# A change to a kernel

A Trainium2 kernel in Tile. Each change is traced through the code before it is run; then its result is given, and at the end why.

## The inputs

The reference program's inputs, by name, type and shape:

~~~text
L0_attn_x: float32 [4, 512, 256]
L0_attn_wq: float32 [2048, 256]
L0_attn_wk: float32 [512, 256]
L0_attn_wv: float32 [512, 256]
L0_attn_wo: float32 [256, 2048]
L0_attn_key_weights: float32 [16]
L0_ffn_router_w: float32 [256, 8]
L0_ffn_router_b: float32 [8]
L0_ffn_expert_w: float32 [8, 256, 256]
L0_ffn_expert_b: float32 [8, 256]
L0_ffn_proj_w: float32 [256, 256]
L0_ffn_proj_b: float32 [256]
L0_ffn_norm_w: float32 [256]
~~~

## The kernel

This version passes the check below.

~~~python
import math
from contextlib import ExitStack
import concourse.bass as bass
import concourse.tile as tile
from concourse import mybir
from concourse.masks import make_causal_mask, make_identity
from concourse._compat import with_exitstack
F32 = mybir.dt.float32
AF = mybir.ActivationFunctionType
ALU = mybir.AluOpType
AX = mybir.AxisListType
P = 128
B = 4
S = 512
D = 256
H = 16
KV = 4
G = H // KV
HD = 128
E = 8
NC = D // P
NT = S // P
HALF = HD // 2
BL = 32
NB = P // BL
LN_EPS = 1e-5
RMS_EPS = 1e-6
LOWEST = -3.0e38
@with_exitstack
def macaron_kernel(ctx: ExitStack, tc: tile.TileContext, x, wq, wk, wv, wo, key_weights, router_w, router_b,
                   expert_w, expert_b, proj_w, proj_b, norm_w, cos, sin, ramp, out):
    nc = tc.nc
    const = ctx.enter_context(tc.tile_pool(name="const", bufs=1))
    work = ctx.enter_context(tc.tile_pool(name="work", bufs=2))
    small = ctx.enter_context(tc.tile_pool(name="small", bufs=3))
    psum = ctx.enter_context(tc.tile_pool(name="psum", bufs=2, space=bass.MemoryType.PSUM))
    xs = [const.tile([P, NT, D], F32, tag=f"x{b}", name=f"x{b}") for b in range(B)]
    rw = const.tile([P, NC, E], F32, tag="rw", name="rw")
    rb = const.tile([P, E], F32, tag="rb", name="rb")
    rmp = const.tile([P, E], F32, tag="rmp", name="rmp")
    ew = const.tile([P, NC, E * D], F32, tag="ew", name="ew")
    eb = const.tile([P, E * D], F32, tag="eb", name="eb")
    pw = const.tile([P, NC, D], F32, tag="pw", name="pw")
    pb = const.tile([P, D], F32, tag="pb", name="pb")
    nw = const.tile([P, D], F32, tag="nw", name="nw")
    wq_sb = const.tile([P, NC, H * HD], F32, tag="wq", name="wq_sb")
    wk_sb = const.tile([P, NC, KV * HD], F32, tag="wk", name="wk_sb")
    wv_sb = const.tile([P, NC, KV * HD], F32, tag="wv", name="wv_sb")
    wo_sb = const.tile([P, H, D], F32, tag="wo", name="wo_sb")
    kws = const.tile([P, H], F32, tag="kws", name="kws")
    cos_sb = const.tile([P, S], F32, tag="cos", name="cos_sb")
    sin_sb = const.tile([P, S], F32, tag="sin", name="sin_sb")
    def load_x(b):
        nc.sync.dma_start(xs[b], x[b * S : (b + 1) * S, :].rearrange("(t p) d -> p t d", p=P))
    load_x(0)
    nc.scalar.dma_start(rw, router_w.rearrange("(c p) e -> p c e", p=P))
    nc.scalar.dma_start(rb, router_b.partition_broadcast(P))
    nc.scalar.dma_start(rmp, ramp.partition_broadcast(P))
    ew_v = ew.rearrange("p c (e f) -> p c e f", f=D)
    for j in range(4):
        for c in range(NC):
            nc.sync.dma_start(
                ew_v[:, c, 2 * j : 2 * j + 2, :],
                expert_w[2 * j : 2 * j + 2, c * P : (c + 1) * P, :].rearrange("e p f -> p e f"),
            )
    nc.scalar.dma_start(eb, expert_b.rearrange("e f -> (e f)").partition_broadcast(P))
    nc.scalar.dma_start(pw, proj_w.rearrange("(c p) f -> p c f", p=P))
    nc.scalar.dma_start(pb, proj_b.partition_broadcast(P))
    nc.scalar.dma_start(nw, norm_w.partition_broadcast(P))
    for b in range(1, B):
        load_x(b)
    nc.sync.dma_start(wk_sb, wk.rearrange("(c p) n -> p c n", p=P))
    nc.sync.dma_start(wv_sb, wv.rearrange("(c p) n -> p c n", p=P))
    nc.sync.dma_start(cos_sb, cos)
    nc.sync.dma_start(sin_sb, sin)
    nc.sync.dma_start(kws, key_weights.partition_broadcast(P))
    nc.sync.dma_start(wq_sb, wq.rearrange("(c p) n -> p c n", p=P))
    nc.sync.dma_start(wo_sb, wo)
    ident = const.tile([P, P], F32, tag="ident", name="ident")
    make_identity(nc, ident)
    mask = const.tile([P, S], F32, tag="mask", name="mask")
    nc.gpsimd.memset(mask[:, : S - P], 0.0)
    make_causal_mask(nc, mask[:, S - P :], mask_val=LOWEST)
    mhalf = const.tile([P, NT], F32, tag="mhalf", name="mhalf")
    nc.gpsimd.memset(mhalf, -0.5)
    nc.gpsimd.tensor_scalar_mul(nw, nw, 0.5)
    nc.gpsimd.tensor_scalar_mul(kws, kws, 1.0 / math.sqrt(HD))
    def layernorm(b, xn, who):
        mv = small.tile([P, NT, 2], F32, tag="mv", name=f"mv_{who}")
        rstd = small.tile([P, NT], F32, tag="rstd", name=f"rstd_{who}")
        for t in range(NT):
            st = small.tile([P, nc.vector.BN_STATS_DIM], F32, tag="st", name=f"st_{who}_{t}")
            nc.vector.bn_stats(st, xs[b][:, t, :])
            nc.vector.bn_aggr(mv[:, t, :], st)
        nc.gpsimd.tensor_scalar_add(rstd, mv[:, :, 1], LN_EPS)
        nc.gpsimd.tensor_tensor(rstd, rstd, mhalf, ALU.pow)
        for t in range(NT):
            nc.vector.tensor_scalar(
                xn[:, t, :], xs[b][:, t, :], mv[:, t, 0:1], rstd[:, t : t + 1], ALU.subtract, ALU.mult
            )
    def transposed(xn, who, tag, bufs):
        xnT = work.tile([P, NC, S], F32, tag=tag, name=f"xnT_{who}", bufs=bufs)
        for c in range(NC):
            pt = psum.tile([P, S], F32, tag="pt", name=f"ptx_{who}_{c}")
            for t in range(NT):
                nc.tensor.transpose(pt[:, t * P : (t + 1) * P], xn[:, t, c * P : (c + 1) * P], ident)
            nc.scalar.copy(xnT[:, c, :], pt)
        return xnT
    def ffn_route(f, b, within=False):
        who = f"f{f}_{b}"
        xn = work.tile([P, NT, D], F32, tag="xf", name=f"xn_{who}", bufs=1)
        layernorm(b, xn, who)
        xnT = transposed(xn, who, "xfT", 1)
        pl = psum.tile([P, NT, E], F32, tag="pj", name=f"pl_{who}")
        for t in range(NT):
            for c in range(NC):
                nc.tensor.matmul(
                    pl[:, t, :], xnT[:, c, t * P : (t + 1) * P], rw[:, c, :], start=(c == 0), stop=(c == NC - 1)
                )
        def st8(n):
            return small.tile([P, NT, E], F32, tag=n, name=f"{n}_{who}", bufs=1)
        def st1(n):
            return small.tile([P, NT], F32, tag=n, name=f"{n}_{who}", bufs=1)
        def wide(a):
            return a.unsqueeze(2).to_broadcast([P, NT, E])
        ramp_b = rmp.unsqueeze(1).to_broadcast([P, NT, E])
        def pick(values, n):
            top, last = st1(f"top{n}"), st1(f"last{n}")
            hit = st8(f"hit{n}")
            nc.vector.tensor_reduce(top, values, AX.X, ALU.max)
            nc.vector.tensor_tensor(hit, values, wide(top), ALU.is_equal)
            nc.vector.tensor_tensor(hit, hit, ramp_b, ALU.mult)
            nc.vector.tensor_reduce(last, hit, AX.X, ALU.max)
            nc.vector.tensor_tensor(hit, hit, wide(last), ALU.is_equal)
            return top, hit
        lg, rest, fw = st8("lg"), st8("rest"), st8("fw")
        nc.vector.tensor_tensor(lg, pl, rb.unsqueeze(1).to_broadcast([P, NT, E]), ALU.add)
        top1, hit1 = pick(lg, 1)
        nc.vector.scalar_tensor_tensor(rest, hit1, LOWEST, lg, ALU.mult, ALU.add)
        top2, hit2 = pick(rest, 2)
        e2, w1 = st1("e2"), st1("w1")
        nc.vector.tensor_tensor(e2, top2, top1, ALU.subtract)
        nc.scalar.activation(e2, e2, AF.Exp)
        nc.vector.tensor_scalar_add(w1, e2, 1.0)
        nc.vector.reciprocal(w1, w1)
        if within:
            nc.vector.tensor_scalar_mul(w1, w1, 0.5)
        nc.vector.tensor_tensor(e2, e2, w1, ALU.mult)
        nc.vector.tensor_tensor(hit1, hit1, wide(w1), ALU.mult)
        nc.vector.tensor_tensor(hit2, hit2, wide(e2), ALU.mult)
        nc.vector.tensor_tensor(fw, hit1, hit2, ALU.add)
        for t in range(NT):
            nc.gpsimd.tensor_tensor(xn[:, t, :], xn[:, t, :], pb, ALU.add)
        return xn, xnT, fw
    def ffn_experts(f, b, t, routed, within):
        _, xnT, fw = routed
        who = f"f{f}_{b}_{t}"
        acc = work.tile([P, D], F32, tag="acc", name=f"acc_{who}")
        for j in range(E // 2):
            ph = psum.tile(
                [P, 2 * D], F32, tag="pt" if within else "sc", name=f"ph_{who}_{j}", bufs=2 if within else 3
            )
            for c in range(NC):
                nc.tensor.matmul(
                    ph, xnT[:, c, t * P : (t + 1) * P], ew[:, c, 2 * j * D : (2 * j + 2) * D],
                    start=(c == 0), stop=(c == NC - 1),
                )
            h = work.tile([P, 2 * D], F32, tag="h", name=f"h_{who}_{j}")
            nc.vector.tensor_tensor(h, ph, eb[:, 2 * j * D : (2 * j + 2) * D], ALU.add)
            s = work.tile([P, 2 * D], F32, tag="tb", name=f"s_{who}_{j}", bufs=3)
            if within:
                nc.scalar.activation(s, h, AF.Tanh, scale=0.5)
                nc.vector.scalar_tensor_tensor(s, s, 1.0, h, ALU.add, ALU.mult)
            else:
                nc.scalar.activation(s, h, AF.Silu)
            for i in range(2):
                e = 2 * j + i
                if e == 0:
                    nc.vector.tensor_scalar_mul(acc, s[:, :D], fw[:, t, 0:1])
                else:
                    nc.vector.scalar_tensor_tensor(
                        acc, s[:, i * D : (i + 1) * D], fw[:, t, e : e + 1], acc, ALU.mult, ALU.add
                    )
        return acc
    def ffn_finish(f, b, t, routed, acc):
        xn, _, _ = routed
        who = f"f{f}_{b}_{t}"
        pt = psum.tile([P, NC, P], F32, tag="pt", name=f"ptc_{who}")
        for c in range(NC):
            nc.tensor.transpose(pt[:, c, :], acc[:, c * P : (c + 1) * P], ident)
        accT = work.tile([P, NC, P], F32, tag="accT", name=f"accT_{who}", bufs=1)
        nc.scalar.copy(accT, pt)
        po = psum.tile([P, D], F32, tag="pj", name=f"po_{who}")
        for c in range(NC):
            nc.tensor.matmul(po, accT[:, c, :], pw[:, c, :], start=(c == 0), stop=(c == NC - 1))
        y = xn[:, t, :]
        nc.vector.tensor_tensor(y, po, xn[:, t, :], ALU.add)
        sq = work.tile([P, 2 * D], F32, tag="h", name=f"sq_{who}")[:, :D]
        ms = small.tile([P, 1], F32, tag="ms", name=f"ms_{who}")
        nc.scalar.activation(sq, y, AF.Square, accum_out=ms)
        nc.gpsimd.tensor_scalar(ms, ms, 1.0 / D, RMS_EPS, ALU.mult, ALU.add)
        nc.gpsimd.tensor_tensor(ms, ms, mhalf[:, 0:1], ALU.pow)
        nc.vector.scalar_tensor_tensor(y, y, ms, nw, ALU.mult, ALU.mult)
        nc.gpsimd.tensor_tensor(xs[b][:, t, :], xs[b][:, t, :], y, ALU.add)
        if f == 1:
            r = b * S + t * P
            nc.sync.dma_start(out[r : r + P, :], xs[b][:, t, :])
    def rope(dst, ps, who, scale=None):
        tb = work.tile([P, S], F32, tag="tb", name=f"tb_{who}", bufs=3)
        lo, hi = slice(0, HALF), slice(HALF, HD)
        for o, i, table, t in ((slice(0, HD), slice(0, HD), cos_sb, dst), (lo, hi, sin_sb, tb), (hi, lo, sin_sb, tb)):
            if scale is None:
                nc.vector.tensor_tensor(t[o, :], ps[i, :], table[i, :], ALU.mult)
            else:
                nc.vector.scalar_tensor_tensor(t[o, :], ps[i, :], scale[i, :], table[i, :], ALU.mult, ALU.mult)
        nc.gpsimd.tensor_tensor(dst, dst, tb, ALU.add)
    def attn_prepare(b):
        who = f"a{b}"
        xn = work.tile([P, NT, D], F32, tag="xn", name=f"xn_{who}", bufs=1)
        layernorm(b, xn, who)
        xnT = transposed(xn, who, "xnT", 2)
        v = work.tile([P, NT, KV * HD], F32, tag="v", name=f"v_{who}")
        for t in range(NT):
            pv = psum.tile([P, KV * HD], F32, tag="pj", name=f"pv_{who}_{t}")
            for c in range(NC):
                nc.tensor.matmul(
                    pv, xnT[:, c, t * P : (t + 1) * P], wv_sb[:, c, :], start=(c == 0), stop=(c == NC - 1)
                )
            nc.scalar.copy(v[:, t, :], pv)
        return xnT, v
    def projected(xnT, w, h, who):
        ps = psum.tile([P, S], F32, tag="pj", name=f"pp_{who}")
        for c in range(NC):
            nc.tensor.matmul(
                ps, w[:, c, h * HD : (h + 1) * HD], xnT[:, c, :], start=(c == 0), stop=(c == NC - 1)
            )
        return ps
    def attn_k(b, kv, prep):
        kT = work.tile([P, S], F32, tag="kT", name=f"kT_{b}_{kv}")
        rope(kT, projected(prep[0], wk_sb, kv, f"k_{b}_{kv}"), f"k_{b}_{kv}")
        return kT
    def attn_q(b, h, prep):
        qT = work.tile([P, S], F32, tag="qT", name=f"qT_{b}_{h}", bufs=2 * G)
        rope(qT, projected(prep[0], wq_sb, h, f"q_{b}_{h}"), f"q_{b}_{h}", kws[:, h : h + 1])
        return qT
    def attn_scores(b, kv, ts, qs, kT):
        who = f"{b}_{kv}_{ts[0]}"
        run = sum(t + 1 for t in ts) * G * BL
        turned = work.tile([P, NB, NT * G * BL], F32, tag="turned", name=f"turned_{who}")
        first = 0
        for t in ts:
            n = (t + 1) * P
            nm = small.tile([P, G], F32, tag="nm", name=f"nm_{who}_{t}")
            sums = small.tile([P, G], F32, tag="sums", name=f"sums_{who}_{t}")
            place = turned[:, :, first * G * BL : (first + t + 1) * G * BL]
            prs = []
            for i in range(G):
                ps = psum.tile([P, S], F32, tag="sc", name=f"ps_{who}_{t}_{i}", bufs=3)
                nc.tensor.matmul(ps[:, :n], qs[i][:, t * P : n], kT[:, :n], start=True, stop=True)
                nc.vector.tensor_tensor_reduce(
                    out=ps[:, :n], in0=ps[:, :n], in1=mask[:, S - n :], scale=-1.0, scalar=-LOWEST,
                    op0=ALU.add, op1=ALU.min, accum_out=nm[:, i : i + 1],
                )
                pr = work.tile([P, S], F32, tag="pr", name=f"pr_{who}_{t}_{i}", bufs=5)
                nc.scalar.activation(
                    pr[:, :n], ps[:, :n], AF.Exp, bias=nm[:, i : i + 1], scale=-1.0, accum_out=sums[:, i : i + 1]
                )
                prs.append(pr)
            nc.vector.reciprocal(sums, sums)
            for i, pr in enumerate(prs):
                nc.scalar.mul(pr[:, :n], pr[:, :n], sums[:, i : i + 1])
                nc.vector.transpose(
                    place.rearrange("p c (j g q) -> p g j c q", g=G, q=BL)[:, i],
                    pr[:, :n].rearrange("p (j c k) -> p j c k", c=NB, k=BL),
                )
            first += t + 1
        prT = work.tile([P, NB, NT * G * BL], F32, tag="prT", name=f"prT_{who}")
        for a in range(NB):
            for c in range(NB):
                nc.sync.dma_start(
                    prT[c * BL : (c + 1) * BL, a, :run], turned[a * BL : (a + 1) * BL, c, :run]
                )
        return prT
    def attn_values(b, kv, ts, prT, v):
        oTs = []
        first = 0
        for t in ts:
            who = f"{b}_{kv}_{t}"
            po = psum.tile([P, G * P], F32, tag="po", name=f"pa_{who}", bufs=1)
            for j in range(t + 1):
                nc.tensor.matmul(
                    po.rearrange("p (a r) -> p a r", a=NB), v[:, j, kv * HD : (kv + 1) * HD],
                    prT[:, :, (first + j) * G * BL : (first + j + 1) * G * BL], start=(j == 0), stop=(j == t),
                )
            first += t + 1
            oT = work.tile([P, G, P], F32, tag="oT", name=f"oT_{who}")
            nc.scalar.copy(
                oT.rearrange("p g (a q) -> p g a q", a=NB), po.rearrange("p (a g q) -> p g a q", a=NB, g=G)
            )
            oTs.append((b, kv, t, oT))
        return oTs
    def attn_out(b, kv, t, oT):
        pw_ = psum.tile([P, D], F32, tag="pj", name=f"pw_{b}_{kv}_{t}")
        for i in range(G):
            nc.tensor.matmul(
                pw_, oT[:, i, :], wo_sb[:, kv * G + i, :], start=(i == 0), stop=(i == G - 1)
            )
        nc.vector.tensor_tensor(xs[b][:, t, :], pw_, xs[b][:, t, :], ALU.add)
    def ffn_steps(f, b, within):
        routed = ffn_route(f, b, within)
        yield
        late = None
        for t in range(NT):
            acc = ffn_experts(f, b, t, routed, within)
            if late is not None:
                ffn_finish(f, b, t - 1, routed, late)
            late = acc
            yield
        ffn_finish(f, b, NT - 1, routed, late)
        yield
    PARTS = ((0, 1), (2,), (3,))
    NU = KV * len(PARTS)
    groups = [(b, kv) for b in range(B) for kv in range(KV)]
    units = [(g, ts) for g in range(len(groups)) for ts in PARTS]
    prep, kTs, qTs = {}, {}, {}
    def project(g, heads):
        if g >= len(groups):
            return
        b, kv = groups[g]
        for i in heads:
            if i == 0:
                kTs[g] = attn_k(b, kv, prep[b])
            qTs[g, i] = attn_q(b, kv * G + i, prep[b])
    prTs = {}
    def score(n):
        if n < len(units):
            g, ts = units[n]
            prTs[n] = attn_scores(*groups[g], ts, [qTs[g, i] for i in range(G)], kTs[g])
    for _ in ffn_steps(0, 0, False):
        pass
    prep[0] = attn_prepare(0)
    project(0, range(G))
    score(0)
    project(1, (0,))
    score(1)
    waiting = []
    behind = []
    for n, (g, ts) in enumerate(units):
        b, kv = groups[g]
        u = n % NU
        if u == 0 and b + 1 < B:
            behind.append(ffn_steps(0, b + 1, True))
        if u == 1 and b > 0:
            behind.append(ffn_steps(1, b - 1, True))
        if u == NU // 2 + 1 and b + 1 < B:
            prep[b + 1] = attn_prepare(b + 1)
        part = PARTS.index(ts)
        project(g + (2 if part == 2 else 1), ((1, 2), (3,), (0,))[part])
        score(n + 2)
        for w in waiting:
            attn_out(*w)
        waiting = attn_values(b, kv, ts, prTs.pop(n), prep[b][1])
        while behind:
            try:
                next(behind[0])
                break
            except StopIteration:
                behind.pop(0)
    for w in waiting:
        attn_out(*w)
    for steps in behind:
        for _ in steps:
            pass
    for _ in ffn_steps(1, B - 1, False):
        pass
def kernel(**inputs):
    import numpy as np
    import concourse.bacc as bacc
    from concourse.bass_utils import run_bass_kernel_spmd
    def given(name):
        return np.asarray(inputs["L0_" + name])
    def rows(a):
        return np.ascontiguousarray(a.T)
    inv_freq = np.float32(1.0) / np.power(np.float32(10000.0), np.arange(HALF, dtype=np.float32) / np.float32(HALF))
    ang = inv_freq[:, None] * np.arange(S, dtype=np.float32)[None, :]
    cos, sin = np.cos(ang), np.sin(ang)
    arrays = {
        "x": np.ascontiguousarray(given("attn_x").reshape(B * S, D)),
        "wq": rows(given("attn_wq")),
        "wk": rows(given("attn_wk")),
        "wv": rows(given("attn_wv")),
        "wo": np.ascontiguousarray(given("attn_wo").T.reshape(H, HD, D).transpose(1, 0, 2)),
        "key_weights": given("attn_key_weights"),
        "router_w": given("ffn_router_w"),
        "router_b": given("ffn_router_b"),
        "expert_w": given("ffn_expert_w"),
        "expert_b": given("ffn_expert_b"),
        "proj_w": given("ffn_proj_w"),
        "proj_b": given("ffn_proj_b"),
        "norm_w": given("ffn_norm_w"),
        "cos": np.concatenate([cos, cos]).astype(np.float32),
        "sin": np.concatenate([sin, -sin]).astype(np.float32),
        "ramp": np.arange(E, 0, -1).astype(np.float32),
    }
    nc = bacc.Bacc("TRN2", target_bir_lowering=False, num_devices=1)
    args = [
        nc.dram_tensor(f"in_{name}_dram", a.shape, mybir.dt.from_np(a.dtype), kind="ExternalInput").ap()
        for name, a in arrays.items()
    ]
    out = nc.dram_tensor("out_0_dram", (B * S, D), F32, kind="ExternalOutput").ap()
    with tile.TileContext(nc) as tc:
        macaron_kernel(tc, *args, out)
    r = run_bass_kernel_spmd(nc, [{f"in_{name}_dram": a for name, a in arrays.items()}], core_ids=[0])
    return r.results[0]["out_0_dram"].reshape(B, S, D)
~~~

## The check

Each version is built for the chip and then run in the instruction-level simulator with its race detector on. The run must end, and the outputs must be finite and agree with the reference within bounds. A version can fail by a data race, a semaphore race, a deadlock, NaN or inf, wrong values, a read of memory that it has not written, or a refusal by the build. The simulator fills memory that was never written with NaN and refuses most reads of bytes that still belong to an earlier tile. Tile gives a tile its slot at its first write; tiles of one tag take their slots in the order in which the code first writes them, while other ready work may be reordered; a deadlock over slots is found when the kernel is built. The race detector takes semaphore waits and drains, with what follows from them, as order. Queue order serves between TensorE's matmuls and transposes, except in the row-tile case below; on another engine it does not order a compute instruction's write after an earlier compute instruction's read, whatever the distance. It also counts as data races, when nothing orders them, two engines on one PSUM bank and 32-partition quadrant, reads included; two matmuls from different row tiles of one tiling mode into one bank and quadrant; and two Pool instructions in which different Q7 cores both read or both write the same 16 partitions, the cores being counted from each operand's start partition. A wait on an engine's compute instruction covers its earlier compute instructions. Most reads of SBUF or PSUM bytes last written under another tensor's name are refused, padding included.

## Change 1, to the kernel above

~~~diff
--- before.py
+++ after.py
@@ -3,9 +3,10 @@
 import concourse.bass as bass
 import concourse.tile as tile
 from concourse import mybir
-from concourse.masks import make_causal_mask, make_identity
+from concourse.masks import make_causal_mask, make_identity, make_upper_triangular
 from concourse._compat import with_exitstack
 F32 = mybir.dt.float32
+I32 = mybir.dt.int32
 AF = mybir.ActivationFunctionType
 ALU = mybir.AluOpType
 AX = mybir.AxisListType
@@ -23,6 +24,10 @@
 HALF = HD // 2
 BL = 32
 NB = P // BL
+GB = B - 1
+NK = GB * NT
+SLOTS = 2 * NK + E - 1
+EH = E // 2
 LN_EPS = 1e-5
 RMS_EPS = 1e-6
 LOWEST = -3.0e38
@@ -34,12 +39,11 @@
     work = ctx.enter_context(tc.tile_pool(name="work", bufs=2))
     small = ctx.enter_context(tc.tile_pool(name="small", bufs=3))
     psum = ctx.enter_context(tc.tile_pool(name="psum", bufs=2, space=bass.MemoryType.PSUM))
+    dram = ctx.enter_context(tc.tile_pool(name="dram", bufs=1, space=bass.MemoryType.DRAM))
     xs = [const.tile([P, NT, D], F32, tag=f"x{b}", name=f"x{b}") for b in range(B)]
     rw = const.tile([P, NC, E], F32, tag="rw", name="rw")
     rb = const.tile([P, E], F32, tag="rb", name="rb")
     rmp = const.tile([P, E], F32, tag="rmp", name="rmp")
-    ew = const.tile([P, NC, E * D], F32, tag="ew", name="ew")
-    eb = const.tile([P, E * D], F32, tag="eb", name="eb")
     pw = const.tile([P, NC, D], F32, tag="pw", name="pw")
     pb = const.tile([P, D], F32, tag="pb", name="pb")
     nw = const.tile([P, D], F32, tag="nw", name="nw")
@@ -56,14 +60,21 @@
     nc.scalar.dma_start(rw, router_w.rearrange("(c p) e -> p c e", p=P))
     nc.scalar.dma_start(rb, router_b.partition_broadcast(P))
     nc.scalar.dma_start(rmp, ramp.partition_broadcast(P))
-    ew_v = ew.rearrange("p c (e f) -> p c e f", f=D)
-    for j in range(4):
-        for c in range(NC):
-            nc.sync.dma_start(
-                ew_v[:, c, 2 * j : 2 * j + 2, :],
-                expert_w[2 * j : 2 * j + 2, c * P : (c + 1) * P, :].rearrange("e p f -> p e f"),
-            )
-    nc.scalar.dma_start(eb, expert_b.rearrange("e f -> (e f)").partition_broadcast(P))
+    def experts(who, bias_queue):
+        ews = [work.tile([P, EH, NC, D], F32, tag="turned", name=f"ew_{who}_{i}") for i in range(2)]
+        eb = work.tile([P, E, D], F32, tag="prT", name=f"eb_{who}")
+        for j in range(4):
+            for c in range(NC):
+                e = 2 * j
+                nc.sync.dma_start(
+                    ews[e // EH][:, e % EH : e % EH + 2, c, :],
+                    expert_w[e : e + 2, c * P : (c + 1) * P, :].rearrange("e p f -> p e f"),
+                )
+        bias_queue.dma_start(
+            eb.rearrange("p e f -> p (e f)"), expert_b.rearrange("e f -> (e f)").partition_broadcast(P)
+        )
+        return ews, eb
+    dense = {0: experts(0, nc.scalar)}
     nc.scalar.dma_start(pw, proj_w.rearrange("(c p) f -> p c f", p=P))
     nc.scalar.dma_start(pb, proj_b.partition_broadcast(P))
     nc.scalar.dma_start(nw, norm_w.partition_broadcast(P))
@@ -76,6 +87,13 @@
     nc.sync.dma_start(kws, key_weights.partition_broadcast(P))
     nc.sync.dma_start(wq_sb, wq.rearrange("(c p) n -> p c n", p=P))
     nc.sync.dma_start(wo_sb, wo)
+    wb = dram.tile([E, P, NC + 1, D], F32, tag="wb", name="wb")
+    for i in range(2):
+        nc.sync.dma_start(
+            wb[i * EH : (i + 1) * EH, :, :NC, :].rearrange("e p c f -> p e (c f)"),
+            dense[0][0][i].rearrange("p e c f -> p e (c f)"),
+        )
+    nc.sync.dma_start(wb[:, :, NC, :].rearrange("e p f -> p e f"), dense[0][1])
     ident = const.tile([P, P], F32, tag="ident", name="ident")
     make_identity(nc, ident)
     mask = const.tile([P, S], F32, tag="mask", name="mask")
@@ -83,6 +101,21 @@
     make_causal_mask(nc, mask[:, S - P :], mask_val=LOWEST)
     mhalf = const.tile([P, NT], F32, tag="mhalf", name="mhalf")
     nc.gpsimd.memset(mhalf, -0.5)
+    before = const.tile([P, P], F32, tag="before", name="before")
+    make_upper_triangular(nc, before, val=1.0, diag=False)
+    ones = const.tile([P, P], F32, tag="ones", name="ones")
+    nc.gpsimd.memset(ones, 1.0)
+    tri = const.tile([P, E, E], F32, tag="tri", name="tri")
+    nc.gpsimd.memset(tri, 1.0)
+    nc.gpsimd.affine_select(
+        out=tri, in_=tri, compare_op=ALU.is_gt, fill=0.0, base=0, pattern=[[1, E], [-1, E]], channel_multiplier=0
+    )
+    count = const.tile([P, P], F32, tag="count", name="count")
+    nc.gpsimd.iota(count, pattern=[[1, P]], base=0, channel_multiplier=0, allow_small_or_imprecise_dtypes=True)
+    tens = const.tile([P, NK], F32, tag="tens", name="tens")
+    nc.gpsimd.iota(tens, pattern=[[P, NK]], base=0, channel_multiplier=0, allow_small_or_imprecise_dtypes=True)
+    token = const.tile([P, NK], F32, tag="token", name="token")
+    nc.gpsimd.iota(token, pattern=[[P, NK]], base=0, channel_multiplier=1, allow_small_or_imprecise_dtypes=True)
     nc.gpsimd.tensor_scalar_mul(nw, nw, 0.5)
     nc.gpsimd.tensor_scalar_mul(kws, kws, 1.0 / math.sqrt(HD))
     def layernorm(b, xn, who):
@@ -106,8 +139,9 @@
                 nc.tensor.transpose(pt[:, t * P : (t + 1) * P], xn[:, t, c * P : (c + 1) * P], ident)
             nc.scalar.copy(xnT[:, c, :], pt)
         return xnT
-    def ffn_route(f, b, within=False):
+    def ffn_route(f, b, group=None):
         who = f"f{f}_{b}"
+        k = NT * (b - group.first) if group else 0
         xn = work.tile([P, NT, D], F32, tag="xf", name=f"xn_{who}", bufs=1)
         layernorm(b, xn, who)
         xnT = transposed(xn, who, "xfT", 1)
@@ -126,14 +160,14 @@
         ramp_b = rmp.unsqueeze(1).to_broadcast([P, NT, E])
         def pick(values, n):
             top, last = st1(f"top{n}"), st1(f"last{n}")
-            hit = st8(f"hit{n}")
+            hit = group.hits[:, n - 1, k : k + NT, :] if group else st8(f"hit{n}")
             nc.vector.tensor_reduce(top, values, AX.X, ALU.max)
             nc.vector.tensor_tensor(hit, values, wide(top), ALU.is_equal)
             nc.vector.tensor_tensor(hit, hit, ramp_b, ALU.mult)
             nc.vector.tensor_reduce(last, hit, AX.X, ALU.max)
             nc.vector.tensor_tensor(hit, hit, wide(last), ALU.is_equal)
             return top, hit
-        lg, rest, fw = st8("lg"), st8("rest"), st8("fw")
+        lg, rest = st8("lg"), st8("rest")
         nc.vector.tensor_tensor(lg, pl, rb.unsqueeze(1).to_broadcast([P, NT, E]), ALU.add)
         top1, hit1 = pick(lg, 1)
         nc.vector.scalar_tensor_tensor(rest, hit1, LOWEST, lg, ALU.mult, ALU.add)
@@ -143,8 +177,17 @@
         nc.scalar.activation(e2, e2, AF.Exp)
         nc.vector.tensor_scalar_add(w1, e2, 1.0)
         nc.vector.reciprocal(w1, w1)
-        if within:
-            nc.vector.tensor_scalar_mul(w1, w1, 0.5)
+        if group:
+            nc.vector.tensor_scalar_mul(group.w[:, 0, k : k + NT], w1, 0.5)
+            nc.vector.tensor_tensor(group.w[:, 1, k : k + NT], e2, group.w[:, 0, k : k + NT], ALU.mult)
+            nc.vector.tensor_tensor(group.both[:, k : k + NT, :], hit1, hit2, ALU.add)
+            for i in range(k, k + NT):
+                nc.gpsimd.tensor_tensor(group.above[:, i + 1, :], group.above[:, i, :], group.both[:, i, :], ALU.add)
+            nc.sync.dma_start(
+                group.xn[k * P : (k + NT) * P, :].rearrange("(t p) d -> p t d", p=P), xn
+            )
+            return
+        fw = st8("fw")
         nc.vector.tensor_tensor(e2, e2, w1, ALU.mult)
         nc.vector.tensor_tensor(hit1, hit1, wide(w1), ALU.mult)
         nc.vector.tensor_tensor(hit2, hit2, wide(e2), ALU.mult)
@@ -152,38 +195,160 @@
         for t in range(NT):
             nc.gpsimd.tensor_tensor(xn[:, t, :], xn[:, t, :], pb, ALU.add)
         return xn, xnT, fw
-    def ffn_experts(f, b, t, routed, within):
+    def ffn_experts(f, b, t, routed, weights):
         _, xnT, fw = routed
+        ews, eb = weights
         who = f"f{f}_{b}_{t}"
-        acc = work.tile([P, D], F32, tag="acc", name=f"acc_{who}")
+        acc = work.tile([P, 2, D], F32, tag="ga", name=f"acc_{who}")[:, 0, :]
         for j in range(E // 2):
-            ph = psum.tile(
-                [P, 2 * D], F32, tag="pt" if within else "sc", name=f"ph_{who}_{j}", bufs=2 if within else 3
-            )
+            ph = psum.tile([P, 2, D], F32, tag="sc", name=f"ph_{who}_{j}", bufs=3)
+            i = 2 * j % EH
             for c in range(NC):
                 nc.tensor.matmul(
-                    ph, xnT[:, c, t * P : (t + 1) * P], ew[:, c, 2 * j * D : (2 * j + 2) * D],
+                    ph, xnT[:, c, t * P : (t + 1) * P], ews[2 * j // EH][:, i : i + 2, c, :],
                     start=(c == 0), stop=(c == NC - 1),
                 )
-            h = work.tile([P, 2 * D], F32, tag="h", name=f"h_{who}_{j}")
-            nc.vector.tensor_tensor(h, ph, eb[:, 2 * j * D : (2 * j + 2) * D], ALU.add)
-            s = work.tile([P, 2 * D], F32, tag="tb", name=f"s_{who}_{j}", bufs=3)
-            if within:
-                nc.scalar.activation(s, h, AF.Tanh, scale=0.5)
-                nc.vector.scalar_tensor_tensor(s, s, 1.0, h, ALU.add, ALU.mult)
-            else:
-                nc.scalar.activation(s, h, AF.Silu)
+            h = work.tile([P, 2, D], F32, tag="h", name=f"h_{who}_{j}")
+            nc.vector.tensor_tensor(h, ph, eb[:, 2 * j : 2 * j + 2, :], ALU.add)
+            s = work.tile([P, 2, D], F32, tag="tb", name=f"s_{who}_{j}", bufs=3)
+            nc.scalar.activation(s, h, AF.Silu)
             for i in range(2):
                 e = 2 * j + i
                 if e == 0:
-                    nc.vector.tensor_scalar_mul(acc, s[:, :D], fw[:, t, 0:1])
+                    nc.vector.tensor_scalar_mul(acc, s[:, i, :], fw[:, t, 0:1])
                 else:
-                    nc.vector.scalar_tensor_tensor(
-                        acc, s[:, i * D : (i + 1) * D], fw[:, t, e : e + 1], acc, ALU.mult, ALU.add
+                    nc.vector.scalar_tensor_tensor(acc, s[:, i, :], fw[:, t, e : e + 1], acc, ALU.mult, ALU.add)
+        return acc
+    class Group:
+        def __init__(self, f, first):
+            self.f, self.first = f, first
+            self.xn = dram.tile([NK * P, D], F32, tag=f"xn{f}", name=f"xn_dram{f}")
+            self.rows = dram.tile([SLOTS * P, D], F32, tag=f"rows{f}", name=f"rows{f}")
+            def kept(shape, n, dtype=F32):
+                return small.tile(shape, dtype, tag=n, name=f"{n}_{f}", bufs=1)
+            self.hits = kept([P, 2, NK, E], "hits")
+            self.both = kept([P, NK, E], "both")
+            self.above = kept([P, NK + 1, E], "above")
+            self.w = kept([P, 2, NK], "w")
+            self.slot = kept([P, 2, NK], "slot", I32)
+            self.source = kept([P, SLOTS], "source", I32)
+            self.expert = kept([1, SLOTS], "expert", I32)
+            nc.gpsimd.memset(self.above[:, 0, :], 0.0)
+    def ffn_slots(g):
+        f = g.f
+        def tmp(shape, n, dtype=F32):
+            return small.tile(shape, dtype, tag=n, name=f"{n}_{f}", bufs=1)
+        def wide(shape, n):
+            return work.tile(shape, F32, tag="pr", name=f"{n}_{f}", bufs=5)
+        rank = psum.tile([P, NK + 1, E], F32, tag="pj", name=f"rank_{f}")
+        nc.tensor.matmul(rank[:, :NK, :], ones, g.above[:, :NK, :], start=True, stop=False)
+        nc.tensor.matmul(rank[:, :NK, :], before, g.both, start=False, stop=True)
+        nc.tensor.matmul(rank[:, NK, :], ones, g.above[:, NK, :], start=True, stop=True)
+        more = wide([P, E, NK], "more")
+        nc.vector.tensor_tensor(
+            more, rank[:, NK, :].unsqueeze(2).to_broadcast([P, E, NK]),
+            tens.unsqueeze(1).to_broadcast([P, E, NK]), ALU.is_gt,
+        )
+        tiles, base = tmp([P, E], "tiles"), tmp([P, E], "base")
+        nc.vector.tensor_reduce(tiles, more, AX.X, ALU.add)
+        sums = wide([P, E, E], "lower")
+        nc.vector.tensor_tensor(sums, tiles.unsqueeze(1).to_broadcast([P, E, E]), tri, ALU.mult)
+        nc.vector.tensor_reduce(base, sums, AX.X, ALU.add)
+        pos = wide([P, NK, E], "pos")
+        nc.vector.scalar_tensor_tensor(
+            pos, base.unsqueeze(1).to_broadcast([P, NK, E]), float(P), rank[:, :NK, :], ALU.mult, ALU.add
+        )
+        sel = wide([P, 2, NK, E], "sel")
+        for i in range(2):
+            nc.vector.tensor_tensor(sel[:, i], g.hits[:, i], pos, ALU.mult)
+        slot = tmp([P, 2, NK], "slotf")
+        nc.vector.tensor_reduce(slot, sel, AX.X, ALU.add)
+        nc.vector.tensor_copy(g.slot, slot)
+        upto = wide([P, SLOTS, E], "upto")[0:1]
+        nc.vector.tensor_tensor(
+            upto, base[0:1, :].unsqueeze(1).to_broadcast([1, SLOTS, E]),
+            count[0:1, :SLOTS].unsqueeze(2).to_broadcast([1, SLOTS, E]), ALU.is_le,
+        )
+        number = tmp([P, SLOTS], "number")[0:1]
+        nc.vector.tensor_reduce(number, upto, AX.X, ALU.add)
+        nc.vector.tensor_scalar_add(g.expert, number, -1.0)
+        tile_i, place_i = tmp([P, 2, NK], "tilei", I32), tmp([P, 2, NK], "placei", I32)
+        nc.vector.tensor_single_scalar(tile_i, g.slot, 7, ALU.logical_shift_right)
+        nc.vector.tensor_single_scalar(place_i, g.slot, P - 1, ALU.bitwise_and)
+        tile_f, place_f = tmp([P, 2, NK], "tilef"), tmp([P, 2, NK], "placef")
+        nc.vector.tensor_copy(tile_f, tile_i)
+        nc.vector.tensor_copy(place_f, place_i)
+        source = psum.tile([P, SLOTS], F32, tag="pj", name=f"source_{f}")
+        for i in range(2):
+            inn = work.tile([P, NK, SLOTS], F32, tag="h", name=f"inn_{f}_{i}")
+            nc.vector.tensor_tensor(
+                inn, count[:, :SLOTS].unsqueeze(1).to_broadcast([P, NK, SLOTS]),
+                tile_f[:, i, :].unsqueeze(2).to_broadcast([P, NK, SLOTS]), ALU.is_equal,
+            )
+            nc.vector.tensor_tensor(inn, inn, token.unsqueeze(2).to_broadcast([P, NK, SLOTS]), ALU.mult)
+            for j in range(GB):
+                at = work.tile([P, NT, P], F32, tag="pr", name=f"at_{f}_{i}_{j}", bufs=5)
+                nc.vector.tensor_tensor(
+                    at, count.unsqueeze(1).to_broadcast([P, NT, P]),
+                    place_f[:, i, j * NT : (j + 1) * NT].unsqueeze(2).to_broadcast([P, NT, P]), ALU.is_equal,
+                )
+                for t in range(NT):
+                    k = j * NT + t
+                    nc.tensor.matmul(
+                        source, at[:, t, :], inn[:, k, :], start=(i == 0 and k == 0), stop=(i == 1 and k == NK - 1)
                     )
+        nc.vector.tensor_copy(g.source, source)
+    def ffn_slot_tiles(g, i):
+        who = f"{g.f}_{i}"
+        n = min(2, SLOTS - i)
+        wt = work.tile([P, 2, NC + 1, D], F32, tag="wt", name=f"wt_{who}")
+        xg = work.tile([P, 2, D], F32, tag="xg", name=f"xg_{who}")
+        for m in range(n):
+            e = nc.sync.value_load(g.expert[0:1, i + m : i + m + 1], min_val=0, max_val=E - 1)
+            nc.sync.dma_start(
+                wt[:, m : m + 1], wb[bass.DynSlice(e, 1)].rearrange("e p c f -> p e c f")
+            )
+            nc.gpsimd.indirect_dma_start(
+                xg[:, m, :], None, g.xn[:, :], bass.IndirectOffsetOnAxis(ap=g.source[:, i + m : i + m + 1], axis=0)
+            )
+        pt = psum.tile([P, 2, NC, P], F32, tag="pt", name=f"ptg_{who}")
+        for m in range(n):
+            for c in range(NC):
+                nc.tensor.transpose(pt[:, m, c, :], xg[:, m, c * P : (c + 1) * P], ident)
+        xT = work.tile([P, 2, NC, P], F32, tag="xT", name=f"xT_{who}", bufs=1)
+        nc.scalar.copy(xT[:, :n], pt[:, :n])
+        ph = psum.tile([P, 2, D], F32, tag="pt", name=f"phg_{who}")
+        for m in range(n):
+            for c in range(NC):
+                nc.tensor.matmul(ph[:, m, :], xT[:, m, c, :], wt[:, m, c, :], start=(c == 0), stop=(c == NC - 1))
+        h = work.tile([P, 2, D], F32, tag="h", name=f"hg_{who}")
+        nc.vector.tensor_tensor(h[:, :n], ph[:, :n], wt[:, :n, NC, :], ALU.add)
+        s = work.tile([P, 2, D], F32, tag="tb", name=f"sg_{who}", bufs=3)
+        nc.scalar.activation(s[:, :n], h[:, :n], AF.Tanh, scale=0.5)
+        nc.vector.scalar_tensor_tensor(s[:, :n], s[:, :n], 1.0, h[:, :n], ALU.add, ALU.mult)
+        nc.sync.dma_start(
+            g.rows[i * P : (i + n) * P, :].rearrange("(m p) d -> p m d", p=P), s[:, :n]
+        )
+    def ffn_residual(g, b):
+        k = NT * (b - g.first)
+        xn = work.tile([P, NT, D], F32, tag="xf", name=f"xr_{g.f}_{b}", bufs=1)
+        nc.sync.dma_start(xn, g.xn[k * P : (k + NT) * P, :].rearrange("(t p) d -> p t d", p=P))
+        for t in range(NT):
+            nc.gpsimd.tensor_tensor(xn[:, t, :], xn[:, t, :], pb, ALU.add)
+        return xn
+    def ffn_combine(g, b, t):
+        k = NT * (b - g.first) + t
+        who = f"{g.f}_{b}_{t}"
+        ga = work.tile([P, 2, D], F32, tag="ga", name=f"ga_{who}")
+        for i in range(2):
+            nc.gpsimd.indirect_dma_start(
+                ga[:, i, :], None, g.rows[:, :], bass.IndirectOffsetOnAxis(ap=g.slot[:, i, k : k + 1], axis=0)
+            )
+        acc = ga[:, 0, :]
+        nc.scalar.mul(acc, acc, g.w[:, 0, k : k + 1])
+        nc.vector.scalar_tensor_tensor(acc, ga[:, 1, :], g.w[:, 1, k : k + 1], acc, ALU.mult, ALU.add)
         return acc
-    def ffn_finish(f, b, t, routed, acc):
-        xn, _, _ = routed
+    def ffn_finish(f, b, t, xn, acc):
         who = f"f{f}_{b}_{t}"
         pt = psum.tile([P, NC, P], F32, tag="pt", name=f"ptc_{who}")
         for c in range(NC):
@@ -306,18 +471,27 @@
                 pw_, oT[:, i, :], wo_sb[:, kv * G + i, :], start=(i == 0), stop=(i == G - 1)
             )
         nc.vector.tensor_tensor(xs[b][:, t, :], pw_, xs[b][:, t, :], ALU.add)
-    def ffn_steps(f, b, within):
-        routed = ffn_route(f, b, within)
-        yield
+    def ffn_dense(f, b, weights):
+        routed = ffn_route(f, b)
         late = None
         for t in range(NT):
-            acc = ffn_experts(f, b, t, routed, within)
+            acc = ffn_experts(f, b, t, routed, weights)
             if late is not None:
-                ffn_finish(f, b, t - 1, routed, late)
+                ffn_finish(f, b, t - 1, routed[0], late)
             late = acc
-            yield
-        ffn_finish(f, b, NT - 1, routed, late)
-        yield
+        ffn_finish(f, b, NT - 1, routed[0], late)
+    def ffn_finish_all(g, b):
+        xn = ffn_residual(g, b)
+        late = None
+        for t in range(NT):
+            acc = ffn_combine(g, b, t)
+            if late is not None:
+                ffn_finish(g.f, b, t - 1, xn, late)
+            late = acc
+        ffn_finish(g.f, b, NT - 1, xn, late)
+    def slot_tiles(g, first, pairs):
+        for i in range(first, first + pairs):
+            ffn_slot_tiles(g, 2 * i)
     PARTS = ((0, 1), (2,), (3,))
     NU = KV * len(PARTS)
     groups = [(b, kv) for b in range(B) for kv in range(KV)]
@@ -336,43 +510,54 @@
         if n < len(units):
             g, ts = units[n]
             prTs[n] = attn_scores(*groups[g], ts, [qTs[g, i] for i in range(G)], kTs[g])
-    for _ in ffn_steps(0, 0, False):
-        pass
+    one = Group(0, 1)
+    ffn_dense(0, 0, dense[0])
     prep[0] = attn_prepare(0)
+    ffn_route(0, 1, one)
     project(0, range(G))
     score(0)
     project(1, (0,))
     score(1)
+    gs = {0: one}
+    behind = {
+        0: lambda: (ffn_route(0, 2, one), ffn_route(0, 3, one)),
+        1: lambda: ffn_slots(one),
+        NU + 1: lambda: ffn_finish_all(one, 2),
+        NU + 4: lambda: ffn_finish_all(one, 3),
+        NU + 6: lambda: (gs.update({1: Group(1, 0)}), ffn_route(1, 0, gs[1])),
+        2 * NU + 6: lambda: ffn_route(1, 1, gs[1]),
+        3 * NU + 1: lambda: ffn_route(1, 2, gs[1]),
+        3 * NU + 2: lambda: ffn_slots(gs[1]),
+        3 * NU + 9: lambda: ffn_finish_all(gs[1], 0),
+        3 * NU + 10: lambda: ffn_finish_all(gs[1], 1),
+        3 * NU + 11: lambda: ffn_finish_all(gs[1], 2),
+    }
+    for f, first, shares in ((0, 2, (3, 3, 3, 3, 4)), (1, 3 * NU + 3, (3, 3, 3, 3, 4))):
+        done = 0
+        for n, share in enumerate(shares):
+            behind[first + n] = lambda f=f, done=done, share=share: slot_tiles(gs[f], done, share)
+            done += share
+    prepare_at = {NU - 5: 1, 2 * NU - 5: 2, 3 * NU - 5: 3}
     waiting = []
-    behind = []
     for n, (g, ts) in enumerate(units):
         b, kv = groups[g]
-        u = n % NU
-        if u == 0 and b + 1 < B:
-            behind.append(ffn_steps(0, b + 1, True))
-        if u == 1 and b > 0:
-            behind.append(ffn_steps(1, b - 1, True))
-        if u == NU // 2 + 1 and b + 1 < B:
-            prep[b + 1] = attn_prepare(b + 1)
+        if n in prepare_at:
+            nb = prepare_at[n]
+            if nb == 1:
+                ffn_finish_all(one, 1)
+            prep[nb] = attn_prepare(nb)
         part = PARTS.index(ts)
         project(g + (2 if part == 2 else 1), ((1, 2), (3,), (0,))[part])
         score(n + 2)
         for w in waiting:
             attn_out(*w)
         waiting = attn_values(b, kv, ts, prTs.pop(n), prep[b][1])
-        while behind:
-            try:
-                next(behind[0])
-                break
-            except StopIteration:
-                behind.pop(0)
+        if n in behind:
+            behind[n]()
+    dense[1] = experts(1, nc.sync)
     for w in waiting:
         attn_out(*w)
-    for steps in behind:
-        for _ in steps:
-            pass
-    for _ in ffn_steps(1, B - 1, False):
-        pass
+    ffn_dense(1, B - 1, dense[1])
 def kernel(**inputs):
     import numpy as np
     import concourse.bacc as bacc
~~~

### Trace

1. Hunks in order.
- Imports and constants: `I32`, `make_upper_triangular`; GB=3, NK=12, SLOTS=2·12+8−1=31, EH=4.
- New DRAM pool; const tiles `ew` and `eb` removed.
- `experts`: two [P,4,2,256] tiles under tag "turned", one [P,8,256] under "prT".
- `wb` [8,128,3,256] in DRAM, filled from those tiles.
- New constants `before`, `ones`, `tri`, `count`, `tens`, `token`.
- `ffn_route` gets a group path: writes `hits`, `w`, `both`, `above`, DRAM `xn`.
- `ffn_experts`: `acc` under "ga", `ph` always under "sc".
- New `Group`, `ffn_slots` (PSUM "pj", tags "pr", "h"), `ffn_slot_tiles` ("wt", "xg", "xT", "pt"), `ffn_residual` ("xf"), `ffn_combine` ("ga").
- `ffn_dense`, `ffn_finish_all`, `slot_tiles`; a new schedule through `behind` and `prepare_at`.

2. SBUF space per partition. Removed: `ew` 16384 B, `eb` 8192 B, "acc" 2×1024 B; 26624 B in all. Added: "wt" 2×6144, "xg" 2×2048, "xT" 2048, "ga" 2×2048, `before`, `ones`, `count` 512 each, `tri` 256, `tens` and `token` about 128, small tiles about 2.5 KB. That is about 26.9 KB, level with what left. The shared tags do not grow: "turned" and "prT" hold 4·512·4 = 8192 B, equal to `ews` and `eb`; `inn` is 12·31·4 = 1488 B under the 2048 B "h"; `upto` is 992 B under "pr". PSUM tags are unchanged: 2+2+3+1 = 8 banks. The growth is small; the allocator's padding is not printed, so a refusal for space cannot be shown.

3. Tag sharing with "turned" (bufs=2). Can `score(0)` starve? `ews` take both slots. Their readers are the `wb` DMAs and `ffn_dense(0, 0, dense[0])`, all before `score(0)` in the code and independent of it, so the slots come free. `experts(1, nc.sync)` follows the loop; the last `turned` (unit 47) is scored at n=45 and the last `prT` is read at n=47. No cycle forms.

4. Expert loads. j=0..3 gives e=0,2,4,6, tile `e // EH` = 0,0,1,1, offset 0,2,0,2. Every byte of both tiles is written. `ffn_experts` reads `ews[2 * j // EH][:, i : i + 2, c, :]` with i = 0,2,0,2, the same mapping. `wb[..., :NC, :]` and `wb[:, :, NC, :]` together cover `wb`.

5. The accumulation in `rank`. Shape [P,13,8] fp32 is 416 B, one bank. The three matmuls are `start=True, stop=False`, then `start=False, stop=True` into `rank[:, :NK, :]`, then `start=True` into `rank[:, NK, :]`. The Trainium skill, "PSUM — Partial Sum Buffer", states that a first matmul clears the written-bits of the bank but not the data, and that matmuls complete in program order. The third starts after the first group closed, so columns 0..95 keep their sums. `source` is one group of 24 matmuls with a single start. `ph[:, m, :]` closes m=0 before m=1 starts.

6. Slot arithmetic. `above[:, i+1] = above[:, i] + both[:, i]` from a zeroed row 0. `ones` gives the counts of earlier tiles, `before` is meant to add earlier partitions of the same tile: out[p] = Σ_q before[q,p]·both[q], which needs 1 where q<p, a strict upper triangle. The helper's body is not printed; the name and `diag=False` fit. `tri` has value i−j > 0, so `base[i]` sums `tiles[j]` for j<i. `tiles[e]` counts k with total > 128k, the ceiling of total/128, at most 12 since a token hits an expert once. The totals sum to 3072 = 24·128, so the ceilings sum to at most 24+7 = 31 = SLOTS. The largest slot is below 31·128 = 3968, the row count of `rows`.

7. `expert[s]` = (count of e with base[e] ≤ s) − 1. base[0]=0 keeps it ≥0, and it is ≤7. An empty expert shares its base with the next, and the later one is chosen, which is right. Unused places in `source` sum to 0, so they gather token 0, a written row. `token` = 128k+p matches the row order `(t p) d` at offset `k * P`.

8. Operand legality in `ffn_slots`. Each vector instruction has at most one PSUM input (`rank` or `source`). `upto`, `number` and `g.expert` all start at partition 0. The shift and mask are int32 to int32. `pos` uses 3-D patterns. The Pool adds on `above` start all operands at partition 0, so each core keeps its own 16 partitions.

9. `slot_tiles` by hand. Shares 3,3,3,3,4 give pairs 0..15, i = 0,2,…,30. For i=0..28, n=2. For i=30, `n = min(2, SLOTS - i)` = 1: writes `wt[:, 0:1]`, `xg[:, 0]`, `pt[:, 0]`, `ph[:, 0]`, and every read is cut by `[:, :n]`. Rows 0..3967 are all written at units 2..6, before `ffn_finish_all(one, 1)` at n=7 gathers from `g.rows[:, :]`. For group 1 they are written at 39..43, before 45..47. The weight 0.5 in `w[:, 0]` pairs with (tanh(h/2)+1)·h = 2·silu(h), and `w[:, 1]` inherits it.

10. Order on `xs`. `ffn_route(1, 0)` at n=18: batch 0's last values come at n=11, its `attn_out` at n=12. Batch 1: n=24 before route at 30. Batch 2: `attn_out` at n=36, route at 37. Finishes of batches 2 and 3 at n=13 and 16 precede `attn_prepare` at 19 and 31. `prep[1]` at n=7 is first used by `project(g + 2, (0,))` at n=8 (g=2, group 4). All in order.

11. Group 1 reuses the bufs=1 tags. Its `memset(self.above[:, 0, :])` at n=18 follows group 0's last reader of `above` at n=1; `w` and `slot` were last read at n=16. Released in code order, no cycle. "xf": each route's `xn` is read by its transposes and the DRAM store before the next writer. "pr" (5 slots) in `ffn_slots`: `more`, `lower`, `pos`, `sel`, `upto`, then `at`; each earlier tile's readers precede the sixth write.

12. `nc.sync.value_load(g.expert...)` is a sequencer read of a tile the vector engine writes, 62 times in all, each feeding a `bass.DynSlice` DMA. Is it ordered? It names the tile as an operand outside any critical section, so Tile's dependency tracking applies, also for the rewrite at n=38, long after the last load at n=6. Register demand: each DMA needs a "wt" slot (bufs=2), but the loads do not, so they could be scheduled early and many values could be live together. The allocator is not printed, and the Trainium skill does not say.

13. Weighing. No printed line gives a certain fault: indices stay in bounds, accumulation groups do not interleave, slot reuse follows code order. The open risks are a build refusal (registers, space, dynamic slice) and the unseen mask helper. The riskiest new access is the indirect gather from `g.rows`, closed by `SLOTS = 2 * NK + E - 1` and by the share lists covering all 31 tiles before the first `ffn_combine`. The forecast is a pass.

Verdict before the run: it passes the check (chance of passing: 62 in 100).

### Result

The version passed the check. It also gave the right result on a Trainium2 chip.

## Why change 1 passed

A near version deadlocked:

~~~text
DeadlockException: Deadlock detected!
Tile above_1_3777 (needed by I-3782, InstMemset from kernel.py::236) is waiting for a slot of tag 'above' of pool 'small' (bufs=1); all of that tag's slots are held by above_0_154.
Tile xn_f0_1_434 (needed by I-451, InstTensorScalarPtr from kernel.py::131) is waiting for a slot of tag 'xf' of pool 'work' (bufs=1); all of that tag's slots are held by xn_f0_0_160.
If the tiles on a line above must be live at the same time, raise bufs= for their tag or give some of them another tag.
  line 596, in kernel: with tile.TileContext(nc) as tc:
~~~

From that version to this one:

~~~diff
--- before.py
+++ after.py
@@ -472,5 +472,5 @@
             )
         nc.vector.tensor_tensor(xs[b][:, t, :], pw_, xs[b][:, t, :], ALU.add)
-    def ffn_dense(f, b, weights, behind):
+    def ffn_dense(f, b, weights):
         routed = ffn_route(f, b)
         late = None
@@ -480,5 +480,4 @@
                 ffn_finish(f, b, t - 1, routed[0], late)
             late = acc
-            behind(t)
         ffn_finish(f, b, NT - 1, routed[0], late)
     def ffn_finish_all(g, b):
@@ -513,6 +512,7 @@
             prTs[n] = attn_scores(*groups[g], ts, [qTs[g, i] for i in range(G)], kTs[g])
     one = Group(0, 1)
-    ffn_dense(0, 0, dense[0], lambda t: ffn_route(0, 1, one) if t == NT - 1 else None)
+    ffn_dense(0, 0, dense[0])
     prep[0] = attn_prepare(0)
+    ffn_route(0, 1, one)
     project(0, range(G))
     score(0)
@@ -558,5 +558,5 @@
     for w in waiting:
         attn_out(*w)
-    ffn_dense(1, B - 1, dense[1], lambda t: None)
+    ffn_dense(1, B - 1, dense[1])
 def kernel(**inputs):
     import numpy as np
~~~

The weakest place is the single slot of tag "xf": `xn = work.tile([P, NT, D], F32, tag="xf", ..., bufs=1)` in `ffn_route`. The dense path keeps this tile until its last `ffn_finish`, which reads and rewrites `xn[:, t, :]`. The deciding rule: with bufs=1, every reader of the earlier tile must be able to finish without the next tile's first write. The message shows the breach; the cycle is read from the code.

In the near version `behind(t)` ran `ffn_route(0, 1, one)` at t = NT − 1, ahead of `ffn_finish(f, b, NT - 1, routed[0], late)`. So `xn_f0_1_434` waited for the slot held by `xn_f0_0_160`. That finish needs a "pt" tile (`ptc`), written in code order after the route's two `ptx` tiles, whose transposes read the new `xn`. Its "pj" tile `po` likewise follows the route's `pl`, which needs the new `xnT`. Since tiles of one tag are first written in code order, either edge closes the cycle; the message names neither. `above_1_3777` waits downstream: `above_0_154` is held until the blocked route and `ffn_slots` have read it.

This version calls `ffn_dense(0, 0, dense[0])` whole and `ffn_route(0, 1, one)` afterwards, so `xn_f0_0` is released first. The earlier kernel ran its `ffn_steps` generators one after another, to the same effect. The deadlock was found at build and gave no program.

The trace in hindsight. Steps 6 and 9 (at most 31 tiles, 3968 rows, all written before the first gather) and step 11 carried the forecast. Step 11 covered "xf" for group routes only; it never traced the dense `xn`, live until the last `ffn_finish`, where the near version deadlocked, nor the `xn` of `ffn_residual` under the same tag. Step 6 rested on the unprinted `make_upper_triangular`, step 12 on the unprinted allocator and an assumption about `value_load` tracking, step 2 on an estimate of the small tiles. The build settles space, registers and `bass.DynSlice`; the values, in the simulator and on the chip, show that the ranks built with `before` gave each token a place of its own. They do not settle the triangle's orientation: either strict triangle numbers a tile's tokens of one expert without repeats, so step 6's q<p is not required for a right result.

To carry over. When a call that writes a new tile of a bufs=1 tag is moved in the schedule, find the last reader of the tag's previous tile and check that it stands earlier in the code. If it stands later, follow its other tags, such as a shared PSUM tag, for a wait on the new tile.
